# A change to a kernel

A Trainium2 kernel in Tile for eight cores. Each change is traced through the code before it is run; then its result is given, and at the end why.

## The inputs

From the reference program:

~~~python
kernel_name = 'mk_cond_resid_d2_seqx_r2_710a6b'
~~~

The reference program's inputs, by name, type and shape, before any split over the cores:

~~~text
x: bfloat16 [8, 512, 512]
cond_1024: bfloat16 [8, 512]
mask_Bx1x1xS_ff0: bfloat16 [8, 1, 1, 512]
L0_cond_c_attn_w: bfloat16 [512, 1536]
L0_cond_c_attn_b: bfloat16 [1536]
L0_cond_c_proj_w: bfloat16 [512, 512]
L0_cond_c_proj_b: bfloat16 [512]
L0_cond_uk_w: bfloat16 [512, 512]
L0_cond_uk_b: bfloat16 [512]
L0_cond_uv_w: bfloat16 [512, 512]
L0_cond_uv_b: bfloat16 [512]
L1_cond_Wx: bfloat16 [512, 512]
L1_cond_Wh: bfloat16 [512, 512]
L1_cond_b: bfloat16 [512]
~~~

## The kernel

This version passes the check below.

~~~python
import concourse.bass as bass
from concourse import mybir
from concourse.libnrt import PhysicalAddress, logical_to_physical_core_id
from concourse.masks import make_identity
from concourse.kernels.custom_comms.operand import get_peer_info
BF = mybir.dt.bfloat16
F32 = mybir.dt.float32
ACT = mybir.ActivationFunctionType
ALU = mybir.AluOpType
ENG = mybir.EngineType
RANKS = ("core_a", "core_b", "hbm")
T, D, H, HD = 512, 512, 16, 32
L = 8
C = T // L
E = 48
W = 4
GROUPS = [(0, 0, 32), (0, 32, 48), (1, 0, 32), (1, 32, 48), (0, 48, 64), (1, 48, 64)]
def input_shard_spec():
    return {
        "x": (RANKS, None, None),
        "cond_1024": (RANKS, None),
        "mask_Bx1x1xS_ff0": (RANKS, None, None, None),
    }
def to_rank0(arm):
    first = arm.logical - arm.logical % 8
    pa = PhysicalAddress.from_phys(
        logical_to_physical_core_id(first, arm.node_id_4), node_id=arm.node_id_4
    )
    return get_peer_info(arm.pa, pa)
def from_ranks(arm):
    total = 0
    for r in range(1, 8):
        pa = PhysicalAddress.from_phys(
            logical_to_physical_core_id(arm.logical + r, arm.node_id_4), node_id=arm.node_id_4
        )
        total += bin(get_peer_info(pa, arm.pa).peer_dma_mask).count("1")
    return total
class Plan:
    LAT = {"PE": 200, "ACT": 180, "DVE": 110, "POOL": 110}
    def __init__(self, rings):
        self.rings, self.tasks = rings, []
    def add(self, eng, deps, emit, take=None, free=None, at=0, bias=0):
        t = dict(eng=eng, deps=[d for d in deps if d is not None], emit=emit, take=take, free=free, at=at, bias=bias,
                 i=len(self.tasks), users=[])
        for d in t["deps"]:
            d["users"].append(t)
        self.tasks.append(t)
        return t
    def order(self):
        for t in reversed(self.tasks):
            t["tail"] = min(t["eng"].values()) + t["bias"] + max([u["tail"] + 190 for u in t["users"]], default=0)
        free = {}
        taken = {r: [] for r in self.rings}
        left, out = list(self.tasks), []
        while left:
            best = None
            for t in left:
                if any("end" not in d for d in t["deps"]):
                    continue
                ready0 = t["at"]
                if t["take"]:
                    old = taken[t["take"]]
                    n = len(old) - self.rings[t["take"]]
                    if n >= 0:
                        if "freed" not in old[n]:
                            continue
                        ready0 = max(ready0, old[n]["freed"] + 180)
                for e, dur in t["eng"].items():
                    ready = max([ready0] + [d["end"] + (self.LAT[d["on"]] if d["on"] != e else 60 if e == "DVE" else 0)
                                            for d in t["deps"]])
                    start = max(ready, free.get(e, 0))
                    key = (start + (0 if len(t["eng"]) == 1 else dur // 8), -t["tail"], t["i"])
                    if best is None or key < best[0]:
                        best = (key, t, e, start, dur)
            _, t, e, start, dur = best
            t["on"], t["start"], t["end"] = e, start, start + dur
            free[e] = t["end"]
            if t["take"]:
                taken[t["take"]].append(t)
            if t["free"] is not None:
                t["free"]["freed"] = t["end"]
            left.remove(t)
            out.append(t)
        return out
def kernel(tc, ins, outs):
    nc = tc.nc
    x, out = ins["x"], outs[0]
    scale = float(HD) ** -0.5
    with (
        tc.sbuf_pool(name="const", bufs=1) as cp,
        tc.sbuf_pool(name="work", bufs=2) as wp,
    ):
        vec = cp.tile([32, 128], BF, name="vec")
        x_sb = cp.tile([128, 4, D], BF, name="x_sb")
        wq, wk, wv, wo, wx, wh, uk, uv = (
            cp.tile([128, 4, 512], BF, name=n) for n in ("wq", "wk", "wv", "wo", "wx", "wh", "uk", "uv"))
        bv = cp.tile([128, 512], BF, name="bv")
        img = cp.tile([128, 512], BF, name="img")
        ca = ins["L0_cond_c_attn_w"].rearrange("(k p) e -> p k e", p=128)
        cab = ins["L0_cond_c_attn_b"]
        rows = lambda ap, n: ap.rearrange("(r p) -> r p", r=n)
        tiled = lambda n: ins[n].rearrange("(k p) e -> p k e", p=128)
        nc.sync.dma_start(out=x_sb[:, 0, :], in_=x[0, 0:128, :])
        nc.scalar.dma_start(out=vec[0:8, :], in_=rows(cab[0:1024], 8))
        nc.sync.dma_start(out=wq[:], in_=ca[:, :, 0:512])
        nc.scalar.dma_start(out=vec[24:28, :], in_=rows(ins["mask_Bx1x1xS_ff0"][0, 0, 0, :], 4))
        nc.sync.dma_start(out=wk[:], in_=ca[:, :, 512:1024])
        nc.scalar.dma_start(out=vec[12:16, :], in_=rows(ins["L0_cond_uk_b"], 4))
        nc.scalar.dma_start(out=vec[16:20, :], in_=rows(ins["L0_cond_uv_b"], 4))
        nc.scalar.dma_start(out=vec[28:32, :], in_=rows(ins["cond_1024"][0, :], 4))
        nc.sync.dma_start(out=x_sb[:, 1, :], in_=x[0, 128:256, :])
        nc.gpsimd.dma_start(out=vec[8:12, :], in_=rows(ins["L0_cond_c_proj_b"], 4))
        nc.gpsimd.dma_start(out=vec[20:24, :], in_=rows(ins["L1_cond_b"], 4))
        nc.sync.dma_start(out=wv[:], in_=ca[:, :, 1024:1536])
        nc.scalar.dma_start(out=img[:], in_=ins["cond_1024"][0, :].partition_broadcast(128))
        nc.sync.dma_start(out=uk[:], in_=tiled("L0_cond_uk_w"))
        nc.scalar.dma_start(out=bv[:], in_=cab[1024:1536].partition_broadcast(128))
        nc.sync.dma_start(out=uv[:], in_=tiled("L0_cond_uv_w"))
        nc.sync.dma_start(out=x_sb[:, 2:4, :], in_=x[0, 256:512, :].rearrange("(b p) d -> p b d", p=128))
        nc.sync.dma_start(out=wo[:], in_=tiled("L0_cond_c_proj_w"))
        nc.sync.dma_start(out=wx[:], in_=tiled("L1_cond_Wx"))
        nc.sync.dma_start(out=wh[:], in_=tiled("L1_cond_Wh"))
        zero = cp.tile([128, 512], BF, name="zero")
        nc.vector.memset(zero[:], 0.0)
        ident = cp.tile([128, 128], BF, name="ident")
        make_identity(nc, ident[:])
        v_aug = cp.tile([128, 4, H, HD + 1], BF, name="v_aug")
        nc.gpsimd.memset(v_aug[:, :, :, HD : HD + 1], 1.0)
        bm = cp.tile([128, 4, H], BF, name="bm")
        nc.gpsimd.memset(bm[:], 1.0)
        nc.gpsimd.affine_select(out=bm[:], in_=bm[:], pattern=[[128, 4], [-32, H]],
                                compare_op=ALU.is_ge, fill=0.0, base=0, channel_multiplier=1)
        nc.gpsimd.affine_select(out=bm[:], in_=bm[:], pattern=[[-128, 4], [32, H]],
                                compare_op=ALU.is_ge, fill=0.0, base=31, channel_multiplier=-1)
        vi = cp.tile([H, 2, 2, 4, HD + 1], BF, name="vi")
        nc.gpsimd.memset(vi[:], 0.0)
        hot = cp.tile([H, 4, 2, 2], BF, name="hot")
        nc.gpsimd.memset(hot[:], 0.0)
        nc.gpsimd.affine_select(out=hot[:], in_=hot[:], pattern=[[-4, 4], [-2, 2], [-1, 2]],
                                compare_op=ALU.not_equal, fill=1.0, base=0, channel_multiplier=1)
        st = [cp.tile([128, 4, C + 1], BF, name=f"st{i}") for i in range(W)]
        nc.gpsimd.memset(st[0][:], 0.0)
        nc.gpsimd.memset(st[1][:], 0.0)
        cols = cp.tile([128, 32], F32, name="cols")
        xT = cp.tile([128, 4, T], BF, name="xT")
        qT = cp.tile([128, 4, T], BF, name="qT")
        kT = cp.tile([128, 4, T], BF, name="kT")
        ki = cp.tile([128, 4, H], BF, name="ki")
        imgc = cp.tile([128, 8], F32, name="imgc")
        x1T = cp.tile([128, 4, 2, C, 4], BF, name="x1T")
        xwT = cp.tile([128, 4, 2, C, 4], BF, name="xwT")
        hst = cp.tile([128, 4, 2, C, 4], BF, name="hst")
        rz = cp.tile([128, 4, 2, 2, 4], F32, name="rz")
        Y = [cp.tile([4 * (c1 - c0), 8, D], BF, name=f"Y{i}") for i, (_, c0, c1) in enumerate(GROUPS)]
        BQ, BK, BP, BUK, BUV, B1, MK, IM = (slice(4 * i, 4 * i + 4) for i in range(8))
        def evac(eng, dst, src, b=None, n=128):
            if eng == "DVE":
                if b is None:
                    nc.vector.tensor_copy(out=dst, in_=src)
                else:
                    bias = cols[:, b].unsqueeze(2)
                    if len(dst.shape) == 4:
                        bias = bias.unsqueeze(3)
                    nc.vector.tensor_tensor(out=dst, in0=src, in1=bias.to_broadcast(list(dst.shape)), op=ALU.add)
            elif b is None:
                nc.scalar.activation(out=dst, in_=src, func=ACT.Copy)
            else:
                for m in range(4):
                    nc.scalar.activation(out=dst[:, m], in_=src[:, m], func=ACT.Identity,
                                         bias=cols[:, b.start + m : b.start + m + 1])
        ps_s = tc.psum_pool(name="ps_s", bufs=2)
        ps_a = tc.psum_pool(name="ps_a", bufs=2)
        ps_m = tc.psum_pool(name="ps_m", bufs=2)
        ALL = {ENG.PE, ENG.Activation, ENG.DVE, ENG.Pool}
        with tc.manual_schedule(engines=ALL), ps_m as pm:
            with ps_s as psS, ps_a as psA:
                plan = Plan({"mm": 2, "s": 2, "acc": 2, "pr": 6})
                add = plan.add
                tl = {}
                def mm_tile(key, shape, dt=F32):
                    tl[key] = pm.tile(shape, dt, name="mm", tag="mm")
                    return tl[key]
                def warm():
                    p = pm.tile([128, 512], F32, name="mm", tag="mm")
                    for _ in range(8):
                        nc.tensor.matmul(p[:], lhsT=zero[:, 0:128], rhs=zero[:], start=True, stop=True)
                def t_vectors():
                    def a(e):
                        p = mm_tile("vec", [128, 32], BF)
                        nc.tensor.transpose(p[:], vec[:], ident[0:32, 0:32])
                    def b(e):
                        nc.vector.tensor_copy(out=cols[:], in_=tl["vec"][:])
                        for i in range(W):
                            nc.vector.tensor_copy(out=st[i][:, :, 0], in_=cols[:, IM])
                    ta = add({"PE": 70}, [], a, take="mm", at=4000)
                    return add({"DVE": 340}, [ta], b, free=ta)
                X_AT = [2600, 6600, 12500, 12500]
                def t_xt(tb):
                    t = slice(tb * 128, tb * 128 + 128)
                    def a(e):
                        p = mm_tile(("xt", tb), [128, 4, 128], BF)
                        for k in range(4):
                            nc.tensor.transpose(p[:, k, :], x_sb[:, tb, k * 128 : k * 128 + 128], ident[:])
                    ta = add({"PE": 260}, [], a, take="mm", at=X_AT[tb])
                    return add({"DVE": 331, "ACT": 478}, [ta], lambda e: evac(e, xT[:, :, t], tl["xt", tb][:]), free=ta)
                def t_qk(tb, w, dst, b, at, dep):
                    t = slice(tb * 128, tb * 128 + 128)
                    def a(e):
                        p = mm_tile((b.start, tb), [128, 4, 128])
                        for m in range(4):
                            for k in range(4):
                                nc.tensor.matmul(p[:, m, :], lhsT=w[:, k, m * 128 : m * 128 + 128], rhs=xT[:, k, t],
                                                 start=(m == 0 and k == 0), stop=(k == 3), skip_group_check=True)
                    ta = add({"PE": 900}, [dep], a, take="mm", at=at)
                    return add({"DVE": 602, "ACT": 640}, [ta, vecs], lambda e: evac(e, dst[:, :, t], tl[b.start, tb][:], b), free=ta)
                def t_v(tb, dep):
                    t = slice(tb * 128, tb * 128 + 128)
                    def a(e):
                        p = mm_tile(("v", tb), [128, H, HD])
                        for k in range(4):
                            nc.tensor.matmul(p[:], lhsT=xT[:, k, t], rhs=wv[:, k, :], start=(k == 0), stop=(k == 3))
                    def b(e):
                        nc.vector.tensor_tensor(out=v_aug[:, tb, :, 0:HD], in0=tl["v", tb][:],
                                                in1=bv[:].rearrange("p (h d) -> p h d", d=HD), op=ALU.add)
                    ta = add({"PE": 900}, [dep], a, take="mm", at=9000)
                    return add({"DVE": 602}, [ta], b, free=ta)
                def t_image():
                    junk = wp.tile([128, 512], BF, name="junk")
                    last = []
                    for i, (w, b, at) in enumerate(((uk, BUK, 10500), (uv, BUV, 12000))):
                        ts = []
                        for j in range(4):
                            def a(e, w=w, i=i, j=j):
                                nc.vector.tensor_tensor_reduce(
                                    out=junk[:], in0=w[:, j, :], in1=img[:], scale=1.0, scalar=0.0,
                                    op0=ALU.mult, op1=ALU.add, accum_out=imgc[:, 4 * i + j : 4 * i + j + 1])
                            ts.append(add({"DVE": 620}, [vecs], a, at=at))
                        def c(e, i=i, b=b):
                            nc.vector.tensor_tensor(out=imgc[:, 4 * i : 4 * i + 4], in0=imgc[:, 4 * i : 4 * i + 4],
                                                    in1=cols[:, b], op=ALU.add)
                            if i == 0:
                                nc.vector.tensor_tensor(out=ki[:], in0=bm[:],
                                                        in1=imgc[:, 0:4].unsqueeze(2).to_broadcast([128, 4, H]), op=ALU.mult)
                        last.append(add({"DVE": 80 if i else 220}, ts, c))
                    dv = wp.tile([128, 4, 128], BF, name="dv")
                    def d(e):
                        for g in range(4):
                            nc.vector.tensor_scalar(out=dv[:, g, :], in0=ident[:], scalar1=imgc[:, 4 + g : 5 + g],
                                                    scalar2=None, op0=ALU.mult)
                    def m(e):
                        p = mm_tile("vi", [H, 4, 2, 2, HD])
                        for g in range(4):
                            nc.tensor.matmul(p[:, g], lhsT=bm[:, g, :], rhs=dv[:, g, :], start=(g == 0), stop=True,
                                             skip_group_check=True)
                    def f(e):
                        for a in range(2):
                            nc.vector.tensor_copy(out=vi[:, a, :, :, 0:HD], in_=tl["vi"][:, :, a].rearrange("p g r d -> p r g d"))
                            nc.vector.tensor_copy(out=vi[:, a, :, :, HD], in_=hot[:, :, a].rearrange("p g r -> p r g"))
                    td = add({"DVE": 650}, [last[1]], d)
                    tm = add({"PE": 240}, [td], m, take="mm")
                    return last[0], add({"DVE": 800}, [tm], f, free=tm)
                def t_image_scores(tb, q):
                    t = slice(tb * 128, tb * 128 + 128)
                    def a(e):
                        p = mm_tile(("psi", tb), [H, 128])
                        for g in range(4):
                            nc.tensor.matmul(p[:], lhsT=ki[:, g, :], rhs=qT[:, g, t], start=(g == 0), stop=(g == 3))
                    def b(e):
                        tl["pimg", tb] = wp.tile([H, 128], BF, name="pimg", bufs=4)
                        nc.scalar.activation(out=tl["pimg", tb][:], in_=tl["psi", tb][:], func=ACT.Exp, scale=scale)
                    ta = add({"PE": 240}, [q, imk], a, take="mm")
                    return add({"ACT": 160}, [ta], b, free=ta)
                def t_unit(tb, a, j, q, k, v, first):
                    t, kk = slice(tb * 128, tb * 128 + 128), slice(j * 128, j * 128 + 128)
                    def sc(e):
                        s = tl["s", tb, a, j] = psS.tile([128, 2, 4, 128], F32, name="s")
                        for g in range(4):
                            for r in range(2):
                                o = 32 * (2 * a + r)
                                nc.tensor.matmul(s[:, r, g, :], lhsT=kT[o : o + 32, g, kk], rhs=qT[o : o + 32, g, t],
                                                 start=True, stop=True, skip_group_check=True)
                    def ex(e):
                        pr = tl["p", tb, a, j] = wp.tile([128, 2, 4, 128], BF, name="pr", bufs=6)
                        nc.scalar.activation(out=pr[:], in_=tl["s", tb, a, j][:], func=ACT.Exp, scale=scale,
                                             bias=cols[:, MK.start + j : MK.start + j + 1])
                    def di(e):
                        pr = tl["p", tb, a, j]
                        nc.gpsimd.affine_select(out=pr[:], in_=pr[:], pattern=[[0, 8], [1, 128]],
                                                compare_op=ALU.is_ge, fill=0.0, base=0, channel_multiplier=-1)
                    def pv(e):
                        if first:
                            tl["acc", tb, a] = psA.tile([128, 512], F32, name="acc")
                        o = tl["acc", tb, a][:, 0 : 8 * (HD + 1)].rearrange("p (r g d) -> p r g d", r=2, g=4)
                        for r in range(2):
                            for g in range(4):
                                nc.tensor.matmul(o[:, r, g, :], lhsT=tl["p", tb, a, j][:, r, g, :],
                                                 rhs=v_aug[:, j, 4 * g + 2 * a + r, :],
                                                 start=(first and r == 0 and g == 0), stop=False, skip_group_check=True)
                    ts = add({"PE": 260}, [q, k], sc, take="s")
                    te = add({"ACT": 1000}, [ts], ex, take="pr", free=ts)
                    td = add({"POOL": 1040}, [te], di) if j == tb else te
                    tp = add({"PE": 215}, [td, v, prev_pv[0]], pv, take="acc" if first else None, free=te)
                    prev_pv[0] = tp
                    return tp
                def t_finish(tb, a, acc, pvs, pimg):
                    def m(e):
                        nc.tensor.matmul(tl["acc", tb, a][:, 0 : 8 * (HD + 1)], lhsT=tl["pimg", tb][:],
                                         rhs=vi[:, a].rearrange("p r g d -> p (r g d)"),
                                         start=False, stop=True, skip_group_check=True)
                    def n(e):
                        if ("ctx", tb) not in tl:
                            tl["ctx", tb] = wp.tile([128, 4, 2, 2, HD], BF, name="ctx")
                        o = tl["acc", tb, a][:, 0 : 8 * (HD + 1)].rearrange("p (r g d) -> p r g d", r=2, g=4)
                        nc.vector.reciprocal(out=rz[:, tb, a], in_=o[:, :, :, HD])
                        nc.vector.tensor_tensor(out=tl["ctx", tb][:, :, a].rearrange("p g r d -> p r g d"), in0=o[:, :, :, 0:HD],
                                                in1=rz[:, tb, a].unsqueeze(3).to_broadcast([128, 2, 4, HD]), op=ALU.mult)
                    tm = add({"PE": 135}, [pvs, pimg, imv], m)
                    return add({"DVE": 500}, [tm], n, free=acc)
                def t_flip(tb, deps):
                    def m(e):
                        p = mm_tile(("ct", tb), [128, 4, 128], BF)
                        for g in range(4):
                            nc.tensor.transpose(p[:, g, :], tl["ctx", tb][:, g].rearrange("p a r d -> p (a r d)"), ident[:])
                    def n(e):
                        tl["cT", tb] = wp.tile([128, 4, 128], BF, name="ctxT")
                        evac(e, tl["cT", tb][:], tl["ct", tb][:])
                    tm = add({"PE": 260}, deps, m, take="mm")
                    return add({"DVE": 331, "ACT": 478}, [tm], n, free=tm)
                uvc = lambda ap: ap.rearrange("p (c u v) -> p u c v", u=2, v=4)
                def t_proj(tb, dep):
                    cc = slice(tb * 16, tb * 16 + 16)
                    def m(e):
                        p = mm_tile(("pp", tb), [128, 4, 2, 64])
                        for m in range(4):
                            o = p[:, m].rearrange("p u (c v) -> p u c v", v=4)
                            for k in range(4):
                                nc.tensor.matmul(o, lhsT=wo[:, k, m * 128 : m * 128 + 128], rhs=uvc(tl["cT", tb][:, k, :]),
                                                 start=(m == 0 and k == 0), stop=False, skip_group_check=True)
                            nc.tensor.matmul(o, lhsT=x_sb[:, tb, m * 128 : m * 128 + 128], rhs=uvc(ident[:]),
                                             start=False, stop=True, skip_group_check=True)
                    tm = add({"PE": 1100}, [dep], m, take="mm", at=14500)
                    dst = x1T[:, :, :, cc, :].rearrange("p m u c v -> p m u (c v)")
                    return add({"DVE": 602, "ACT": 640}, [tm, vecs], lambda e: evac(e, dst, tl["pp", tb][:], BP), free=tm)
                def t_xw(tb, dep):
                    cc = slice(tb * 16, tb * 16 + 16)
                    def m(e):
                        p = mm_tile(("pw", tb), [128, 4, 2, 64])
                        for m in range(4):
                            for k in range(4):
                                nc.tensor.matmul(p[:, m], lhsT=wx[:, k, m * 128 : m * 128 + 128],
                                                 rhs=x1T[:, k, :, cc, :].rearrange("p u c v -> p u (c v)"),
                                                 start=(m == 0 and k == 0), stop=(k == 3), skip_group_check=True)
                    tm = add({"PE": 900}, [dep], m, take="mm", at=16500)
                    dst = xwT[:, :, :, cc, :].rearrange("p m u c v -> p m u (c v)")
                    return add({"DVE": 602, "ACT": 640}, [tm, vecs], lambda e: evac(e, dst, tl["pw", tb][:], B1), free=tm)
                def before(w, s, k, c0, c1):
                    return st[w][:, k, c0:c1] if s == 0 else hst[:, k, (s - 1) // 4, c0:c1, (s - 1) % 4]
                def after(w, s, km, c0, c1):
                    if s == L - 1 and w < W - 1:
                        return st[w + 1][:, km, c0 + 1 : c1 + 1]
                    return hst[:, km, s // 4, c0:c1, s % 4]
                def t_step0(s, dep):
                    def m(e):
                        p = mm_tile(("h", s), [128, 4, E])
                        nc.tensor.matmul(p[:], lhsT=ident[:], rhs=xwT[:, :, s // 4, 0:E, s % 4], start=True, stop=False,
                                         skip_group_check=True)
                        for k in range(4):
                            for m in range(4):
                                nc.tensor.matmul(p[:, m], lhsT=wh[:, k, m * 128 : m * 128 + 128], rhs=before(0, s, k, 0, E),
                                                 start=False, stop=(k == 3), skip_group_check=True)
                    def n(e):
                        nc.scalar.activation(out=after(0, s, slice(0, 4), 0, E), in_=tl["h", s][:], func=ACT.Tanh)
                    tm = add({"PE": 560}, [dep], m, take="mm", at=18500)
                    return add({"ACT": 220}, [tm], n, free=tm)
                for _ in range(2):
                    warm()
                vecs = t_vectors()
                prev_pv = [None]
                xts = [t_xt(tb) for tb in range(4)]
                qs = [t_qk(tb, wq, qT, BQ, 4300, xts[tb]) for tb in range(4)]
                ks = [t_qk(tb, wk, kT, BK, 5900, xts[tb]) for tb in range(4)]
                vs = [t_v(tb, xts[tb]) for tb in range(4)]
                imk, imv = t_image()
                isc = [t_image_scores(tb, qs[tb]) for tb in range(4)]
                last = None
                for tb in range(4):
                    halves = []
                    for a in range(2):
                        pvs = [t_unit(tb, a, j, qs[tb], ks[j], vs[j], j == tb) for j in [tb, *range(tb)]]
                        halves.append(t_finish(tb, a, pvs[0], pvs[-1], isc[tb]))
                    x1 = t_proj(tb, t_flip(tb, halves))
                    xw = t_xw(tb, x1)
                    if tb == E // 16 - 1:
                        last = xw
                        for s in range(L):
                            last = t_step0(s, last)
                for t in plan.order():
                    t["emit"](t["on"])
            def rows_out(g, p, part):
                u, c0, c1 = GROUPS[g]
                n = 4 * (c1 - c0)
                src = x1T if part == 0 else hst
                for k in range(4):
                    nc.tensor.matmul(p[0:n, k, :], lhsT=src[:, k, u, c0:c1, :].rearrange("p c v -> p (c v)"), rhs=ident[:],
                                     start=(part == 0 and k == 0), stop=(part == 1), skip_group_check=True)
            with tc.psum_pool(name="ps_h", bufs=2) as ph:
                for w in range(1, W):
                    c0, c1 = (E, C) if w == W - 1 else (0, C)
                    for s in range(L):
                        halves = [ph.tile([128, 2, C], F32, name=f"ph{i}") for i in range(2)]
                        def mm(m, k):
                            nc.tensor.matmul(halves[m // 2][:, m % 2, c0:c1], lhsT=wh[:, k, m * 128 : m * 128 + 128],
                                             rhs=before(w, s, k, c0, c1), start=False, stop=(k == 3), skip_group_check=True)
                        for i in range(2):
                            nc.tensor.matmul(halves[i][:, :, c0:c1], lhsT=ident[:], rhs=xwT[:, 2 * i : 2 * i + 2, s // 4, c0:c1, s % 4],
                                             start=True, stop=False, skip_group_check=True)
                        todo = []
                        if w == W - 2 and s == 4:
                            todo = [0, 1]
                        if w == W - 1 and s in (0, 4):
                            todo = [2, 3] if s == 0 else [4]
                        for g in todo:
                            p = ph.tile([128, 4, 128], F32, name="py")
                            rows_out(g, p, 0)
                            rows_out(g, p, 1)
                            n = 4 * (GROUPS[g][2] - GROUPS[g][1])
                            nc.vector.tensor_copy(out=Y[g][:, 0, :], in_=p[0:n].rearrange("p k d -> p (k d)"))
                        for m, k in ((0, 0), (0, 1), (1, 0), (1, 1), (2, 0), (2, 1)):
                            mm(m, k)
                        for m, k in ((0, 2), (0, 3), (1, 2), (1, 3)):
                            mm(m, k)
                        nc.scalar.activation(out=after(w, s, slice(0, 2), c0, c1), in_=halves[0][:, :, c0:c1], func=ACT.Tanh)
                        for m, k in ((3, 0), (3, 1), (2, 2), (2, 3), (3, 2), (3, 3)):
                            mm(m, k)
                        nc.scalar.activation(out=after(w, s, slice(2, 4), c0, c1), in_=halves[1][:, :, c0:c1], func=ACT.Tanh)
                        if w == W - 2 and s == L - 1:
                            nc.vector.tensor_copy(out=hst[:, :, 1, 0:E, 3], in_=st[W - 1][:, :, 1 : E + 1])
                p = ph.tile([128, 4, 128], F32, name="py")
                rows_out(5, p, 0)
                rows_out(5, p, 1)
                nc.vector.tensor_copy(out=Y[5][:, 0, :], in_=p[0:64].rearrange("p k d -> p (k d)"))
        rowsv = out.rearrange("b (c u v) d -> u c v b d", u=2, v=4)
        NG = len(GROUPS)
        with tc.collective(replica_groups=[list(range(8))], shared_outs=[y[:, 1:8, :] for y in Y], sems=NG) as cc:
            for arm in tc.SwitchCoreId([ENG.Pool, ENG.SP, ENG.Activation], n=256):
                if arm.logical % 8:
                    to = to_rank0(arm)
                    for i in range(NG):
                        cc.remote_dma(Y[i][:, arm.logical % 8, :], Y[i][:, 0, :], remote_sem=cc.sems[i],
                                      pid=to.peer_pid, routing_id=to.peer_routing_id, dma_engine_mask=to.peer_dma_mask)
                else:
                    cc.wait_entry_barrier(synchronizes=[])
                    for i, (u, c0, c1) in enumerate(GROUPS):
                        cc.wait_inc(cc.sems[i], from_ranks(arm), acquire=[Y[i][:, 1:8, :]])
                        for v in range(4):
                            eng = nc.scalar if i == NG - 1 and v % 2 else nc.sync
                            eng.dma_start(out=rowsv[u, c0:c1, v], in_=Y[i][:].rearrange("(c v) b d -> v c b d", v=4)[v])
~~~

## The check

Each version is built for the chip and then run in the instruction-level simulator with its race detector on. The run must end, and the outputs must be finite and agree with the reference within bounds. A version can fail by a data race, a semaphore race, a deadlock, NaN or inf, wrong values, a read of memory that it has not written, or a refusal by the build. The simulator fills memory that was never written with NaN and refuses most reads of bytes that still belong to an earlier tile. Tile gives a tile its slot at its first write; tiles of one tag take their slots in the order in which the code first writes them, while other ready work may be reordered; a deadlock over slots is found when the kernel is built.

## Change 1, to the kernel above

~~~diff
--- before.py
+++ after.py
@@ -14,7 +14,9 @@
 C = T // L
 E = 48
 W = 4
-GROUPS = [(0, 0, 32), (0, 32, 48), (1, 0, 32), (1, 32, 48), (0, 48, 64), (1, 48, 64)]
+V = 2
+U = L // V
+GROUPS = [(u, 0, E) for u in range(U)] + [(u, E, C) for u in range(U)]
 def input_shard_spec():
     return {
         "x": (RANKS, None, None),
@@ -36,7 +38,7 @@
         total += bin(get_peer_info(pa, arm.pa).peer_dma_mask).count("1")
     return total
 class Plan:
-    LAT = {"PE": 200, "ACT": 180, "DVE": 110, "POOL": 110}
+    LAT = {"PE": 210, "ACT": 190, "DVE": 130, "POOL": 130}
     def __init__(self, rings):
         self.rings, self.tasks = rings, []
     def add(self, eng, deps, emit, take=None, free=None, at=0, bias=0):
@@ -147,11 +149,11 @@
         kT = cp.tile([128, 4, T], BF, name="kT")
         ki = cp.tile([128, 4, H], BF, name="ki")
         imgc = cp.tile([128, 8], F32, name="imgc")
-        x1T = cp.tile([128, 4, 2, C, 4], BF, name="x1T")
-        xwT = cp.tile([128, 4, 2, C, 4], BF, name="xwT")
-        hst = cp.tile([128, 4, 2, C, 4], BF, name="hst")
+        x1T = cp.tile([128, 4, U, C, V], BF, name="x1T")
+        xwT = cp.tile([128, 4, U, C, V], BF, name="xwT")
+        hst = cp.tile([128, 4, U, C, V], BF, name="hst")
         rz = cp.tile([128, 4, 2, 2, 4], F32, name="rz")
-        Y = [cp.tile([4 * (c1 - c0), 8, D], BF, name=f"Y{i}") for i, (_, c0, c1) in enumerate(GROUPS)]
+        Y = [cp.tile([V * (c1 - c0), 8, D], BF, name=f"Y{i}") for i, (_, c0, c1) in enumerate(GROUPS)]
         BQ, BK, BP, BUK, BUV, B1, MK, IM = (slice(4 * i, 4 * i + 4) for i in range(8))
         def evac(eng, dst, src, b=None, n=128):
             if eng == "DVE":
@@ -211,7 +213,7 @@
                             for k in range(4):
                                 nc.tensor.matmul(p[:, m, :], lhsT=w[:, k, m * 128 : m * 128 + 128], rhs=xT[:, k, t],
                                                  start=(m == 0 and k == 0), stop=(k == 3), skip_group_check=True)
-                    ta = add({"PE": 900}, [dep], a, take="mm", at=at)
+                    ta = add({"PE": 1060}, [dep], a, take="mm", at=at)
                     return add({"DVE": 602, "ACT": 640}, [ta, vecs], lambda e: evac(e, dst[:, :, t], tl[b.start, tb][:], b), free=ta)
                 def t_v(tb, dep):
                     t = slice(tb * 128, tb * 128 + 128)
@@ -222,7 +224,7 @@
                     def b(e):
                         nc.vector.tensor_tensor(out=v_aug[:, tb, :, 0:HD], in0=tl["v", tb][:],
                                                 in1=bv[:].rearrange("p (h d) -> p h d", d=HD), op=ALU.add)
-                    ta = add({"PE": 900}, [dep], a, take="mm", at=9000)
+                    ta = add({"PE": 1060}, [dep], a, take="mm", at=9000)
                     return add({"DVE": 602}, [ta], b, free=ta)
                 def t_image():
                     junk = wp.tile([128, 512], BF, name="junk")
@@ -296,10 +298,10 @@
                                 nc.tensor.matmul(o[:, r, g, :], lhsT=tl["p", tb, a, j][:, r, g, :],
                                                  rhs=v_aug[:, j, 4 * g + 2 * a + r, :],
                                                  start=(first and r == 0 and g == 0), stop=False, skip_group_check=True)
-                    ts = add({"PE": 260}, [q, k], sc, take="s")
+                    ts = add({"PE": 300}, [q, k], sc, take="s")
                     te = add({"ACT": 1000}, [ts], ex, take="pr", free=ts)
                     td = add({"POOL": 1040}, [te], di) if j == tb else te
-                    tp = add({"PE": 215}, [td, v, prev_pv[0]], pv, take="acc" if first else None, free=te)
+                    tp = add({"PE": 300}, [td, v, prev_pv[0]], pv, take="acc" if first else None, free=te)
                     prev_pv[0] = tp
                     return tp
                 def t_finish(tb, a, acc, pvs, pimg):
@@ -326,43 +328,50 @@
                         evac(e, tl["cT", tb][:], tl["ct", tb][:])
                     tm = add({"PE": 260}, deps, m, take="mm")
                     return add({"DVE": 331, "ACT": 478}, [tm], n, free=tm)
-                uvc = lambda ap: ap.rearrange("p (c u v) -> p u c v", u=2, v=4)
+                uvc = lambda ap: ap.rearrange("p (c u v) -> p u c v", u=U, v=V)
                 def t_proj(tb, dep):
                     cc = slice(tb * 16, tb * 16 + 16)
                     def m(e):
-                        p = mm_tile(("pp", tb), [128, 4, 2, 64])
+                        p = mm_tile(("pp", tb), [128, 4, U, 16 * V])
                         for m in range(4):
-                            o = p[:, m].rearrange("p u (c v) -> p u c v", v=4)
+                            o = p[:, m].rearrange("p u (c v) -> p u c v", v=V)
                             for k in range(4):
                                 nc.tensor.matmul(o, lhsT=wo[:, k, m * 128 : m * 128 + 128], rhs=uvc(tl["cT", tb][:, k, :]),
-                                                 start=(m == 0 and k == 0), stop=False, skip_group_check=True)
-                            nc.tensor.matmul(o, lhsT=x_sb[:, tb, m * 128 : m * 128 + 128], rhs=uvc(ident[:]),
-                                             start=False, stop=True, skip_group_check=True)
-                    tm = add({"PE": 1100}, [dep], m, take="mm", at=14500)
-                    dst = x1T[:, :, :, cc, :].rearrange("p m u c v -> p m u (c v)")
-                    return add({"DVE": 602, "ACT": 640}, [tm, vecs], lambda e: evac(e, dst, tl["pp", tb][:], BP), free=tm)
+                                                 start=(m == 0 and k == 0), stop=(k == 3), skip_group_check=True)
+                    def xb(e):
+                        b = tl["xb", tb] = wp.tile([128, 4, 128], F32, name="xb", bufs=4)
+                        nc.gpsimd.tensor_tensor(out=b[:], in0=xT[:, :, tb * 128 : tb * 128 + 128],
+                                                in1=cols[:, BP].unsqueeze(2).to_broadcast([128, 4, 128]), op=ALU.add)
+                    def ev(e):
+                        for m in range(4):
+                            nc.vector.tensor_tensor(out=x1T[:, m, :, cc, :],
+                                                    in0=tl["pp", tb][:, m].rearrange("p u (c v) -> p u c v", v=V),
+                                                    in1=uvc(tl["xb", tb][:, m]), op=ALU.add)
+                    tx = add({"POOL": 1000}, [xts[tb], vecs], xb)
+                    tm = add({"PE": 1060}, [dep], m, take="mm", at=14500)
+                    return add({"DVE": 780}, [tm, tx], ev, free=tm)
                 def t_xw(tb, dep):
                     cc = slice(tb * 16, tb * 16 + 16)
                     def m(e):
-                        p = mm_tile(("pw", tb), [128, 4, 2, 64])
+                        p = mm_tile(("pw", tb), [128, 4, U, 16 * V])
                         for m in range(4):
                             for k in range(4):
                                 nc.tensor.matmul(p[:, m], lhsT=wx[:, k, m * 128 : m * 128 + 128],
                                                  rhs=x1T[:, k, :, cc, :].rearrange("p u c v -> p u (c v)"),
                                                  start=(m == 0 and k == 0), stop=(k == 3), skip_group_check=True)
-                    tm = add({"PE": 900}, [dep], m, take="mm", at=16500)
+                    tm = add({"PE": 1060}, [dep], m, take="mm", at=16500)
                     dst = xwT[:, :, :, cc, :].rearrange("p m u c v -> p m u (c v)")
                     return add({"DVE": 602, "ACT": 640}, [tm, vecs], lambda e: evac(e, dst, tl["pw", tb][:], B1), free=tm)
                 def before(w, s, k, c0, c1):
-                    return st[w][:, k, c0:c1] if s == 0 else hst[:, k, (s - 1) // 4, c0:c1, (s - 1) % 4]
+                    return st[w][:, k, c0:c1] if s == 0 else hst[:, k, (s - 1) // V, c0:c1, (s - 1) % V]
                 def after(w, s, km, c0, c1):
                     if s == L - 1 and w < W - 1:
                         return st[w + 1][:, km, c0 + 1 : c1 + 1]
-                    return hst[:, km, s // 4, c0:c1, s % 4]
+                    return hst[:, km, s // V, c0:c1, s % V]
                 def t_step0(s, dep):
                     def m(e):
                         p = mm_tile(("h", s), [128, 4, E])
-                        nc.tensor.matmul(p[:], lhsT=ident[:], rhs=xwT[:, :, s // 4, 0:E, s % 4], start=True, stop=False,
+                        nc.tensor.matmul(p[:], lhsT=ident[:], rhs=xwT[:, :, s // V, 0:E, s % V], start=True, stop=False,
                                          skip_group_check=True)
                         for k in range(4):
                             for m in range(4):
@@ -370,10 +379,9 @@
                                                  start=False, stop=(k == 3), skip_group_check=True)
                     def n(e):
                         nc.scalar.activation(out=after(0, s, slice(0, 4), 0, E), in_=tl["h", s][:], func=ACT.Tanh)
-                    tm = add({"PE": 560}, [dep], m, take="mm", at=18500)
+                    tm = add({"PE": 620}, [dep], m, take="mm", at=18500)
                     return add({"ACT": 220}, [tm], n, free=tm)
-                for _ in range(2):
-                    warm()
+                warm()
                 vecs = t_vectors()
                 prev_pv = [None]
                 xts = [t_xt(tb) for tb in range(4)]
@@ -398,12 +406,18 @@
                     t["emit"](t["on"])
             def rows_out(g, p, part):
                 u, c0, c1 = GROUPS[g]
-                n = 4 * (c1 - c0)
+                n = V * (c1 - c0)
                 src = x1T if part == 0 else hst
                 for k in range(4):
                     nc.tensor.matmul(p[0:n, k, :], lhsT=src[:, k, u, c0:c1, :].rearrange("p c v -> p (c v)"), rhs=ident[:],
                                      start=(part == 0 and k == 0), stop=(part == 1), skip_group_check=True)
             with tc.psum_pool(name="ps_h", bufs=2) as ph:
+                def give(g):
+                    p = ph.tile([128, 4, 128], F32, name="py")
+                    rows_out(g, p, 0)
+                    rows_out(g, p, 1)
+                    n = V * (GROUPS[g][2] - GROUPS[g][1])
+                    nc.vector.tensor_copy(out=Y[g][:, 0, :], in_=p[0:n].rearrange("p k d -> p (k d)"))
                 for w in range(1, W):
                     c0, c1 = (E, C) if w == W - 1 else (0, C)
                     for s in range(L):
@@ -412,19 +426,15 @@
                             nc.tensor.matmul(halves[m // 2][:, m % 2, c0:c1], lhsT=wh[:, k, m * 128 : m * 128 + 128],
                                              rhs=before(w, s, k, c0, c1), start=False, stop=(k == 3), skip_group_check=True)
                         for i in range(2):
-                            nc.tensor.matmul(halves[i][:, :, c0:c1], lhsT=ident[:], rhs=xwT[:, 2 * i : 2 * i + 2, s // 4, c0:c1, s % 4],
+                            nc.tensor.matmul(halves[i][:, :, c0:c1], lhsT=ident[:], rhs=xwT[:, 2 * i : 2 * i + 2, s // V, c0:c1, s % V],
                                              start=True, stop=False, skip_group_check=True)
-                        todo = []
-                        if w == W - 2 and s == 4:
-                            todo = [0, 1]
-                        if w == W - 1 and s in (0, 4):
-                            todo = [2, 3] if s == 0 else [4]
-                        for g in todo:
-                            p = ph.tile([128, 4, 128], F32, name="py")
-                            rows_out(g, p, 0)
-                            rows_out(g, p, 1)
-                            n = 4 * (GROUPS[g][2] - GROUPS[g][1])
-                            nc.vector.tensor_copy(out=Y[g][:, 0, :], in_=p[0:n].rearrange("p k d -> p (k d)"))
+                        g = None
+                        if w == W - 2 and s in (2, 4, 6):
+                            g = s // V - 1
+                        if w == W - 1 and s % V == 0:
+                            g = U - 1 + s // V
+                        if g is not None:
+                            give(g)
                         for m, k in ((0, 0), (0, 1), (1, 0), (1, 1), (2, 0), (2, 1)):
                             mm(m, k)
                         for m, k in ((0, 2), (0, 3), (1, 2), (1, 3)):
@@ -434,15 +444,12 @@
                             mm(m, k)
                         nc.scalar.activation(out=after(w, s, slice(2, 4), c0, c1), in_=halves[1][:, :, c0:c1], func=ACT.Tanh)
                         if w == W - 2 and s == L - 1:
-                            nc.vector.tensor_copy(out=hst[:, :, 1, 0:E, 3], in_=st[W - 1][:, :, 1 : E + 1])
-                p = ph.tile([128, 4, 128], F32, name="py")
-                rows_out(5, p, 0)
-                rows_out(5, p, 1)
-                nc.vector.tensor_copy(out=Y[5][:, 0, :], in_=p[0:64].rearrange("p k d -> p (k d)"))
-        rowsv = out.rearrange("b (c u v) d -> u c v b d", u=2, v=4)
+                            nc.vector.tensor_copy(out=hst[:, :, U - 1, 0:E, V - 1], in_=st[W - 1][:, :, 1 : E + 1])
+                give(2 * U - 1)
+        rowsv = out.rearrange("b (c u v) d -> u c v b d", u=U, v=V)
         NG = len(GROUPS)
         with tc.collective(replica_groups=[list(range(8))], shared_outs=[y[:, 1:8, :] for y in Y], sems=NG) as cc:
-            for arm in tc.SwitchCoreId([ENG.Pool, ENG.SP, ENG.Activation], n=256):
+            for arm in tc.SwitchCoreId([ENG.Pool, ENG.SP], n=256):
                 if arm.logical % 8:
                     to = to_rank0(arm)
                     for i in range(NG):
@@ -452,6 +459,5 @@
                     cc.wait_entry_barrier(synchronizes=[])
                     for i, (u, c0, c1) in enumerate(GROUPS):
                         cc.wait_inc(cc.sems[i], from_ranks(arm), acquire=[Y[i][:, 1:8, :]])
-                        for v in range(4):
-                            eng = nc.scalar if i == NG - 1 and v % 2 else nc.sync
-                            eng.dma_start(out=rowsv[u, c0:c1, v], in_=Y[i][:].rearrange("(c v) b d -> v c b d", v=4)[v])
+                        for v in range(V):
+                            nc.sync.dma_start(out=rowsv[u, c0:c1, v], in_=Y[i][:].rearrange("(c v) b d -> v c b d", v=V)[v])
~~~

### Trace

1. The hunks in order:
 - `GROUPS`: V=2, U=4, so eight groups, (u,0,48) for u 0..3 then (u,48,64) for u 0..3.
 - `LAT` and the PE durations: only the emission order that `Plan.order` produces and the engine it picks for a task that may run on DVE or ACT.
 - `x1T`, `xwT`, `hst` become [128,4,4,64,2]; `Y` becomes four [96,8,512] and four [32,8,512] tiles.
 - `uvc` and `t_proj`: identity residual matmul removed, new Pool task `xb` (tag `xb`, 4 bufs), new DVE task `ev`.
 - `t_xw`, `before`, `after`, `t_step0`: 4 becomes V.
 - `warm()` runs once.
 - `rows_out`, `give`, the group schedule in the tail loop, the final copy into `hst`.
 - Collective: `sems=NG` is 8, Activation leaves the switch, all output DMAs go on SP.

2. Space. `x1T` is 4·4·64·2 elements, 4 KiB as before. `Y` goes from 6·8 KiB to 8·8 KiB, growth 16 KiB. `xb` adds 4·128·4 = 2 KiB times 4, so 8 KiB. Weights take 32 KiB; x and its transposes plus q and k take 16 KiB; the three state arrays 12 KiB; `Y` 64 KiB; work tiles near 29 KiB. The whole is about 160 KiB, well below the roughly 208 KiB usable that the Trainium skill's SBUF page gives. PSUM: `mm` 2 banks, `s` 2·2, `acc` 2 make 8; later `mm` 2 plus ph0, ph1, py at 2 each make 8. Neither grew.

3. `t_proj` shapes. `p` is [128,4,4,32] fp32, 2 KiB, one bank. `o` is [128,4,16,2]; `uvc(tl["cT", tb][:, k, :])` splits 128 as c16 u4 v2 and gives [128,4,16,2]. They match. Is the accumulation group still closed and cleared? `start=(m == 0 and k == 0)` clears the bank once; for m=1..3 the bits are clear, so k=0 overwrites and k=1..3 add, as the Trainium skill's PSUM page describes for disjoint columns. `stop=(k == 3)` replaces the stop on the removed matmul.

4. Is the residual still in the sum, once? The removed matmul added x transposed. `xb` computes `xT[:, :, tb*128...] + cols[:, BP]` in fp32, and `ev` adds it to the projection. The bias formerly came from `evac(..., BP)`, which is gone, so it is added once. `xT` holds bf16 x, the same values. For m, `xb[:, m]` is feature block m by token, and `uvc` reorders tokens to u,c,v exactly as in PSUM and `x1T[:, m, :, cc, :]`. All three operands are [128,4,16,2].

5. Operand legality. `xb` runs on GpSimd with `xT`, `cols` and `xb`, all SBUF, so the no-PSUM rule for GpSimd holds. `ev` on VectorE has one PSUM input and one SBUF input, within the one-PSUM-tensor limit, with three free dimensions as the reciprocal multiply in `t_finish` already has. Who writes before the read? `tx` depends on `[xts[tb], vecs]`, the writers of `xT` and `cols`; `ev` depends on `[tm, tx]`. `xts` and `vecs` are bound before `t_proj` is called. The four `xb` tiles each have a slot of their own.

6. Could the new Pool task block its in-order queue against `di`? `Plan.order` emits a task only after all its deps have an "end", and `xb` holds no ring. Every earlier Pool entry is a `di` whose exp was already emitted. No cycle forms there.

7. Could the new durations leave `order()` without a candidate? For `mm`, `t_vectors` has `at=4000` and the first `t_qk` `at=4300`; xt0 from 2600 holds at most one slot, so `vec` takes the other before any q evacuation needs `vecs`. For `pr`, the six units (3,a,0..2) could fill the ring ahead of (3,0,3) if `ks[3]` came very late. Both `qs[3]` and `ks[3]` hang on `xts[3]`, their PE cost is 1060, and six exps cost 6000 on ACT, which also has tb=2 units queued. `ks[3]` is placed well before that. The full order is not worked by hand, so a small doubt stays. Outside the rings, `ctxT` has 2 bufs: the tb=2 flip must follow proj 0 at 14500, and tb=2 x arrives at 12500 with about six 1000-unit exps to do, so proj 0 precedes it.

8. `t_xw` writes `xwT[:, :, :, cc, :]` as [128,4,4,32]; `evac` on DVE unsqueezes the bias twice for a four-dimensional dst; on ACT `dst[:, m]` is [128,4,32]. With V=2, c has stride 2 and v stride 1, so (c v) merges.

9. Recurrence. Step s is at u=s//2, v=s%2. s=0 reads `st[w]`; s=1 reads hst(0,0); s=4 reads hst(1,1); s=7 reads hst(3,0) and writes `st[w+1]` for w<3. The copy to `hst[:, :, U - 1, 0:E, V - 1]` is (3,1), step 7. Correct.

10. Group timing. At w=2, s=2,4,6 give g=0,1,2: s=2 needs hst(0,0:48,0..1), written at s=0,1; s=6 needs u=2, steps 4 and 5, written. At w=3, s=0 gives 3, needing steps 6 and 7 for c<48; step 7 comes from the copy just before. s=2,4,6 give 4,5,6 for c 48..63, steps 0-1, 2-3, 4-5 of w=3. Then `give(7)` after s=7. All eight `Y` are written once. Could w=3 spoil c<48 before group 3? It writes c 48..63 only.

11. `rows_out`: n = 96 or 32, output `p[0:n, k, :]` from partition 0. The start matmul with n=96 clears three whole quadrants, with n=32 one, and later writes cover the same quadrants, so no stale bits are met. `give` copies exactly `p[0:n]` into the n-partition `Y[g][:, 0, :]`. `py` remains the only tag of the tiles in `give`, two slots, each released by its copy. The single `warm` tile is never read.

12. Output. `out` splits 512 as c64 u4 v2; `rowsv[u, c0:c1, v]` is [48 or 16, 8, 512], and Y viewed as v c b d at v has partitions v, v+2, ..., the same shape; dim 0 still carries the partitions. `cc.sems[i]` runs 0..7 with one remote DMA per rank per index, against `from_ranks`. The only explicit Activation instruction in the arms was `nc.scalar` for the last group, removed with the engine. The queue on which `remote_dma` issues is not printed, nor is the collective's semaphore limit; nothing visible needs Activation.

13. Weighing. No fault followed. The riskiest new access is `ev` reading `xb` from Pool, closed by `[tm, tx]`; next is group 3 reading step 7, closed by the copy at the end of w=2. The remaining doubt is the unprinted collective code and the reordered plan. The forecast is that the version passes.

Verdict before the run: it passes the check (chance of passing: 83 in 100).

### Result

The version read memory that it had not written, or went out of bounds.

~~~text
concourse.bass_interp.WorkerFailure: Worker process crashed during simulation: 1 (exit code 1), 2 (exit code 1), 3 (exit code 1), 4 (exit code 1), 5 (exit code 1), 6 (exit code 1), 7 (exit code 1), 8 (exit code 1)
Worker 1 raised RuntimeError: Attempt to read data for sbuf tensor xwT_165 (id: 35) accessed memory that's partially uninitialized
(The other workers' errors are in this exception's `raised`, and on stderr.)
~~~

## Trying a fix

The message says only that a read of `xwT` met bytes not written. Each `t_xw(tb)` fills 16 values of c; `t_step0` reads c 0 to 47, thus blocks 0, 1 and 2. Its first task depends only on `xw` of block 2, through `last = xw`. Blocks 0 and 1 have no users in the plan, so their tails are tiny, and `order()` gives ties for an engine to larger tails. It can emit step 0 before their evacuations, and Tile orders no read behind a later write. The tail loop runs after the whole plan, so it cannot be the reader. The new durations, latencies and the `xb`/`ev` tasks moved an order that had held by luck; which block came late is not printed. A repair must supply all three edges; they belong in `t_step0`, the reader, and also raise those tails.

~~~diff
--- before.py
+++ after.py
@@ -380,5 +380,5 @@
                     def n(e):
                         nc.scalar.activation(out=after(0, s, slice(0, 4), 0, E), in_=tl["h", s][:], func=ACT.Tanh)
-                    tm = add({"PE": 620}, [dep], m, take="mm", at=18500)
+                    tm = add({"PE": 620}, [dep, *xws], m, take="mm", at=18500)
                     return add({"ACT": 220}, [tm], n, free=tm)
                 warm()
@@ -392,4 +392,5 @@
                 isc = [t_image_scores(tb, qs[tb]) for tb in range(4)]
                 last = None
+                xws = []
                 for tb in range(4):
                     halves = []
@@ -399,4 +400,5 @@
                     x1 = t_proj(tb, t_flip(tb, halves))
                     xw = t_xw(tb, x1)
+                    xws.append(xw)
                     if tb == E // 16 - 1:
                         last = xw
~~~

Every step task now follows the evacuations of blocks 0, 1 and 2, so all 48 values of c are written in program order before the read. Block 3 is appended after the steps are built and adds no cycle. No tile or byte is added. The higher tails reorder the plan, which could upset a ring or the two `ctxT` slots, but they pull projections 0 and 1 earlier, the safer direction. A later hidden fault in the tail or collective remains possible. Chance of passing: 83 in 100.

The patched version passed the check.

The run confirms that the added edges suffice in the simulator; the patched version was not run on a chip. It does not show which block was late. The patch cures the fault and keeps the whole change. Steps 1 to 7 gain edges that step 0 already implies. The forecast's "they pull projections 0 and 1 earlier" is unproven: a longer tail raises priority only. The two `ctxT` slots still rest on computed order, with no edge from `t_proj(tb)` to the flip two blocks later.

## Why change 1 failed

The deciding rule is in the code: `Plan.order` emits a task only after each task in its `deps` has an "end"; what neither `deps` nor a ring slot forces is left to the modelled start and then to `tail`. The passing kernel lacked the same two edges and was protected only by its computed order.

The fault is not only the simulator's: the emitted program reads columns before their writer, so the recurrence takes stale bytes (not run).

The trace in hindsight. Step 8 checked the shapes of `xwT[:, :, :, cc, :]`, and step 9 indexed `hst` and `st`; neither asked which tasks write the columns that step 0 reads. Step 1 called the `LAT` and duration edits "only the emission order", and step 7 then checked that order for stalls and ring slots but not for reads whose writers are missing from `deps`.

Step 7's claim that proj 0 comes before the tb=2 flip was estimated, not worked out, and no edge enforces it; the patched version leaves it so. Step 13's "No fault followed" is false, and it chose the wrong risk: `ev` has both its producers as dependencies. Step 6's "Every earlier Pool entry is a `di`" leaves out the other `xb` tasks; its conclusion stands, since `order()` emits those too only after their deps.

To carry over. When a change alters the costs or tasks of a list scheduler whose output is the program order, compare each task's full read range with the tasks that its `deps` reach. When several tasks write the range, each must be reached, directly or through another task's `deps`, even if the old costs happened to place them first.
